# A change to a kernel

A Trainium2 kernel in raw Bass. Each change is traced through the code before it is run; then its result is given, and at the end why.

## The inputs

From the reference program:

~~~python
kernel_name = 'mk_gnn_preln_d1_gnn_r8_6da32f'
_drawn_inputs = setup_inputs
def setup_inputs(seed: int=0):
    np.random.seed(seed)
    _w = jnp.asarray
    def _rec_inputs():
        import jax
        import jax.numpy as jnp
        _gk = jax.random.key(seed)
        x = -0.0003713 + 1 * jax.random.normal(jax.random.fold_in(_gk, 1), (6250, 256), jnp.float32)
        _s = jax.random.randint(jax.random.fold_in(_gk, 2), (50000,), 0, 6250, jnp.int32)
        _d = jax.random.randint(jax.random.fold_in(_gk, 3), (50000,), 0, 6250, jnp.int32)
        _loop = jnp.arange(6250, dtype=jnp.int32)
        src = jnp.concatenate([_s, _d, _loop])
        dst = jnp.concatenate([_d, _s, _loop])
        _o = jnp.argsort(dst, stable=True)
        src = src[_o]
        dst = dst[_o]
        edge_attr_2 = -0.000414295 + 0.999828 * jax.random.normal(jax.random.fold_in(_gk, 12), (106250, 2), jnp.float32)
        node_vec1 = jax.random.uniform(jax.random.fold_in(_gk, 13), (6250, 1), jnp.float32, 0.0, 0.999957)
        return (x, src, dst, edge_attr_2, node_vec1)
    x, src, dst, edge_attr_2, node_vec1 = _rec_inputs()
    def _L0_gnn_setup():
        import jax, jax.numpy as jnp
        import numpy as np
        N_NODES = 6250
        N_EDGES = 100000
        D = 256
        EPS = 1e-08
        BN_EPS = 1e-05
        key = jax.random.key(seed)
        ks = jax.random.split(key, 11)
        return {'h': jax.random.normal(ks[0], (N_NODES, D), jnp.float32), 'eig': jax.random.normal(ks[1], (N_EDGES, 2), jnp.float32), 'snorm_n': jax.random.uniform(ks[2], (N_NODES, 1), jnp.float32), 'W1': jax.random.normal(ks[3], (2 * D, D), jnp.float32) * (1.0 / np.sqrt(2 * D)), 'b1': jnp.zeros((D,), jnp.float32), 'W2': jax.random.normal(ks[4], (4 * D, D), jnp.float32) * (1.0 / np.sqrt(4 * D)), 'b2': jnp.zeros((D,), jnp.float32), 'gamma': jnp.ones((D,), jnp.float32), 'beta': jnp.zeros((D,), jnp.float32), 'src': jax.random.randint(ks[5], (N_EDGES,), 0, N_NODES, jnp.int64 if jax.config.jax_enable_x64 else jnp.int32), 'dst': jax.random.randint(ks[6], (N_EDGES,), 0, N_NODES, jnp.int64 if jax.config.jax_enable_x64 else jnp.int32)}
    _L0_gnn_all = _L0_gnn_setup()
    _L0_gnn_in = {k: v for k, v in _L0_gnn_all.items() if k in ('W1', 'b1', 'W2', 'b2', 'gamma', 'beta')}
    del _L0_gnn_all
    return {'x': x, 'src': src, 'dst': dst, 'edge_attr_2': edge_attr_2, 'node_vec1': node_vec1, 'L0_gnn_W1': _L0_gnn_in['W1'], 'L0_gnn_b1': _L0_gnn_in['b1'], 'L0_gnn_W2': _L0_gnn_in['W2'], 'L0_gnn_b2': _L0_gnn_in['b2'], 'L0_gnn_gamma': _L0_gnn_in['gamma'], 'L0_gnn_beta': _L0_gnn_in['beta']}
def setup_inputs(seed=0):
    import zlib
    import numpy as np
    out = dict(_drawn_inputs(seed))
    spreads = {'L0_gnn_b1': (0.0, 0.292),
     'L0_gnn_b2': (0.0, 0.1),
     'L0_gnn_gamma': (1.0, 0.2),
     'L0_gnn_beta': (0.0, 0.1)}
    factors = {}
    for name, (base, spread) in spreads.items():
        noise = np.random.default_rng([zlib.crc32(name.encode()), seed]).standard_normal(out[name].shape)
        drawn = base * np.exp(spread * noise) if base else spread * noise
        out[name] = jnp.asarray(drawn.astype(out[name].dtype))
    for name, factor in factors.items():
        out[name] = (out[name] * factor).astype(out[name].dtype)
    return out
~~~

## The kernel

This version passes the check below. Parts that the changes do not touch are left out, as marked.

~~~python
from contextlib import ExitStack
import concourse.bass as bass
from concourse import mybir
F32 = mybir.dt.float32
I32 = mybir.dt.int32
U32 = mybir.dt.uint32
ALU = mybir.AluOpType
ACT = mybir.ActivationFunctionType
AX_X = mybir.AxisListType.X
P = 128
D = 256
HALVES = D // P
SUMS = 3
RUNS = 2
RUN_TILES = 2
TILES = RUNS * RUN_TILES
WINDOW = 21
COLS = 64
SEL = SUMS * WINDOW
RING = 3
GROUPS = 6
UNIT_RUNS = RING * RUNS
SUPER = 4
PARTS = HALVES + 1
PLANES = SUMS * PARTS
GEN_SEGS = 4
# ... lines 27 to 37 stand in the diff
NORM_EPS = 1e-5
SUM_EPS = 1e-8
def build(nc, x, src, dst, eig, snorm, W1, b1, W2, b2, gamma, beta, out):
    N = x.shape[0]
    E = src.shape[0]
    tiles = -(-E // P)
    groups = -(-tiles // TILES)
    slots = groups * TILES
    all_runs = groups * RUNS
    periods, rest = divmod(groups, GROUPS)
    margin = -(-N // (groups // RING))
    NB = 2 * margin
    AHEAD = 214
    W = AHEAD + NB
    units = 2 * periods + 2
    per_period = GROUPS * TILES
    last_nb = N - (periods * NB - margin)
    segs = periods + 2
    seg_first = AHEAD - margin - NB
    full, tail_rows = divmod(N, P)
    supers = full // SUPER
    chunks = full + 1
    rows_in = -(-slots // P)
    full_rb, rest_rows = divmod(E // P, P)
    tail_edges = E % P
    assert full % SUPER == 0 and tail_rows and 0 < rest < GROUPS and periods % 2 == 0 and 0 < last_nb <= NB
    assert rows_in == full_rb + 1 and all_runs <= 512 and HALVES * NB <= 512 and margin <= P and seg_first <= 0
    assert segs % GEN_SEGS == 0 and 16 * GEN_SEGS * slots < 65536
    assert W - NB >= margin and margin + seg_first + NB > 0
    h_dram = nc.dram_tensor("h_rows", [N, D], F32).ap()
    init_dram = nc.dram_tensor("first_sums", [segs + 1, P, PLANES, NB], F32).ap()
    ctx = ExitStack()
    with ctx:
# ... lines 71 to 76 left out
        xh = sb("xh", [P, chunks, D])
        y_t = sb("y_t", [P, HALVES, chunks * P])
        h_sb = y_t[:, :, :].rearrange("p h n -> p (h n)").rearrange("p (c n) -> p c n", n=D)
        acc = sb("acc", [P, 2, PLANES, W])
        ring = sb("ring", [P, RING * TILES, D + 1])
        grp = sb("grp", [P, D + 1])
        w1 = sb("w1", [P, 2 * HALVES, D])
        w2 = sb("w2", [P, 4 * HALVES, D])
# ... lines 85 to 106 left out
        h_rows = sb("h_rows_sb", [P, 2, D])
# ... lines 108 to 110 left out
        sn = sb("sn", [P, 2, NB])
        bn = sb("bn", [P, HALVES, periods + 1, 6])
        bases = sb("bases", [1, units, UNIT_RUNS], I32)
        seg_at = sb("seg_at", [1, segs], I32)
        seg_gen = sb("seg_gen", [1, segs], I32)
# ... lines 116 to 131 left out
        early_a = acc[:, 1, :, :].rearrange("p a n -> p (a n)")[:, 0:12 * (D + 1)].rearrange("p (t n) -> p t n", n=D + 1)
        early_b = flat[:, 0:16 * (D + 1)].rearrange("p (t n) -> p t n", n=D + 1)
        early_tiles = EARLY * TILES
        assert early_tiles == RING * TILES + 12 + 16
        hand = [thr[:, 0:D + 1].bitcast(F32), flat[:, 16 * (D + 1):17 * (D + 1)]]
# ... lines 137 to 141 left out
        def early(t):
            if t < RING * TILES:
                return ring[:, t, :]
            if t < RING * TILES + 12:
                return early_a[:, t - RING * TILES, :]
            return early_b[:, t - RING * TILES - 12, :]
        spare_first = EARLY + RING
        spare_end = spare_first + SPARE
        spare_in_slot = [sum(1 for g in range(spare_first, spare_end) if g % RING == k) for k in range(RING)]
        def in_spare(g):
            return isinstance(g, int) and spare_first <= g < spare_end
        def spare(g, t):
            return early_b[:, (g - spare_first) * TILES + t, :]
        assert SPARE * TILES == 16 and spare_end <= 3 * GROUPS
        first_in_slot = [g for k in range(RING) for g in range(EARLY, EARLY + RING) if g % RING == k]
        gen_sel = ring[:, 0:3, :].rearrange("p a n -> p (a n)")[:, 0:SUMS * NB].rearrange("p (v n) -> p v n", v=SUMS)
        gen_rows = ring[:, 4, 0:D]
# ... lines 159 to 161 left out
        gen_keep = acc[:, 1, :, 0:NB]
        bank = [ctx.enter_context(nc.psum_tensor(f"bank{k}", [P, 512], F32)) for k in range(8)]
        group_ps = [bank[k][:, 0:D + 1] for k in (0, 1)]
# ... lines 165 to 190 left out
        tables_set = sem("tables_set")
        x_loaded = sems("x_loaded", supers + 1)
# ... lines 193 to 197 left out
        h_stored = sem("h_stored")
        xh_steps = sem("xh_steps")
        gen_gathered = sems("gen_gathered", segs // GEN_SEGS)
# ... lines 201 to 214 left out
        gathered = sems("gathered", RING)
# ... lines 216 to 221 left out
        passed = sem("passed")
# ... lines 223 to 225 left out
        acc_loaded = sems("acc_loaded", 2)
        acc_shifted = sem("acc_shifted")
        rows_loaded = sem("rows_loaded")
        sn_loaded = sems("sn_loaded", 2)
        h_turned = sem("h_turned")
# ... lines 231 to 239 left out
        diff_ready = sem("diff_ready")
        abs_ready = sem("abs_ready")
        out_done = sem("out_done")
        blk_done = sem("blk_done")
        bn_steps = sem("bn_steps")
        bn_var = sem("bn_var")
        bn_root = sem("bn_root")
        bn_ready = sem("bn_ready")
        y_ready = sem("y_ready")
        y_turned = sem("y_turned")
        fin_ready = sem("fin_ready")
        out_stored = sem("out_stored")
        def super_of(s):
            return (SUPER, P) if s < supers else (1, tail_rows)
        pieces = [(0, 1), (1, 1), (2, 2)] + [(c, SUPER) for c in range(SUPER, full, SUPER)] + [(full, 1)]
        def piece_rows(c, n):
            return tail_rows if c == full else P
        def piece_view(t, c, n, by_rows):
            some = t[c * P:c * P + (n - 1) * P + piece_rows(c, n), :]
            return some.rearrange("(p c) n -> p c n", c=n) if by_rows else some.rearrange("(c p) n -> p c n", c=n)
        def super_rows(t, s):
            n, rows = super_of(s)
            return piece_view(t, s * SUPER, n, s > 0)
        def super_chunks(s):
            return slice(s * SUPER, s * SUPER + super_of(s)[0])
        def known(number, *values):
            return isinstance(number, int) and number in values
        def block_of(j):
            if known(j, 0):
                return 0, margin, margin
            if known(j, periods):
# ... lines 271 to 279 stand in the diff
        def hand_next(i, r):
            return (0, i + 1) if r < HAND_EVERY else (1, i + 2)
        def from_pool(i, r, q):
            groups_in_period = q // RING + 1 - first_in_slot[q % RING] // RING
            if not (isinstance(i, int) and (HAND_FIRST + CYCLE * i + r) * GROUPS + q < spare_end):
                groups_in_period -= spare_in_slot[q % RING]
            tiles = (2 * TILES * CYCLE) * i + TILES * (2 * (HAND_FIRST + r) + groups_in_period)
            if known(HAND_FIRST + CYCLE * i + r, periods) and q == rest - 1:
                tiles = tiles - (slots - edge_tiles)
            if q % RING == HAND_Q % RING:
                done = sum(1 for at in (0, HAND_EVERY) if r > at or (r == at and q >= HAND_Q))
                if isinstance(i, int):
                    tiles = tiles - max(0, 2 * i + done)
                else:
                    tiles = (2 * TILES * CYCLE - 2) * i + (TILES * (2 * (HAND_FIRST + r) + groups_in_period) - done)
            return 16 * tiles
        def has_hand(k, q, r):
            return q == HAND_Q and r % HAND_EVERY == 0 and not (isinstance(k, int) and (k < HAND_FIRST or k >= hand_end))
        assert rest == 4
        def edge_loop(engine, group, part, last_slots=((0, 1), (), (), (2, 3, 4, 5))):
            def period(i, r, n=GROUPS, adds_residual=False):
                k = CYCLE * i + (HAND_FIRST + r)
                b = (HAND_FIRST + r) % 2
                for q in range(n):
                    group(k, b, q, i, r, adds_residual)
                    if known(k, periods):
                        for p in last_slots[q]:
                            part(p, k - 1, 1 - b)
                    elif not known(k, 0):
                        part(q, k - 1, 1 - b)
            def static_period(k, n=GROUPS):
                i, r = divmod(k - HAND_FIRST, CYCLE)
                period(i, r, n, 2 <= k < HAND_FIRST)
            for k in range(HAND_FIRST):
                static_period(k)
            with engine.Fori(0, ADD_CYCLES) as i:
                for r in range(CYCLE):
                    period(i, r, adds_residual=True)
            with engine.Fori(ADD_CYCLES, cycles) as i:
                for r in range(CYCLE):
                    period(i, r)
            for k in range(HAND_FIRST + cycles * CYCLE, periods):
                static_period(k)
            static_period(periods, rest)
            for p in range(GROUPS):
                part(p, periods, 0)
        def carry_waits(engine):
            engine.sem_inc(waits_carried, 1)
        def fast(engine):
            engine.wait_ge(flag_ready, 1)
            return engine.value_load(flag[0:1, 0:1], min_val=0, max_val=1)
        block = ctx.enter_context(nc.Block())
        @block.sync
        def _(sp):
            def load_edges(a, to, loaded):
                sp.dma_start(to[:, 0:full_rb, :], a[0:full_rb * P * P].rearrange("(r t e) -> t r e", r=full_rb, t=P)
                             ).then_inc(loaded, 16)
            def load_edges_rest(a, to, loaded):
                sp.dma_start(to[0:rest_rows, full_rb, :],
                             a[full_rb * P * P:(full_rb * P + rest_rows) * P].rearrange("(t e) -> t e", e=P)
                             ).then_inc(loaded, 16)
                sp.dma_start(to[rest_rows:rest_rows + 1, full_rb, 0:tail_edges],
# ... lines 342 to 351 left out
                             eig[(full_rb * P + rest_rows) * P:E, :].rearrange("(t e) k -> t (e k)", t=1)
                             ).then_inc(eig_loaded, 16)
            load_edges(src, raw_i[0], src_loaded)
            sp.wait_ge(edges_cleared, 2)
            load_edges_rest(src, raw_i[0], src_loaded)
            for s in range(supers + 1):
                if s == 2:
                    load_edges(dst, raw_i[1], dst_loaded)
                    load_edges_rest(dst, raw_i[1], dst_loaded)
                if s == 5:
                    load_weights()
                n, rows = super_of(s)
                sp.dma_start(xh[0:rows, super_chunks(s), :], super_rows(x, s)).then_inc(x_loaded[s], 16)
            sp.wait_ge(acc_zeroed, 1)
            sp.dma_start(init_dram[0], acc[:, 0, :, 0:NB]).then_inc(gen_stored, 16)
            for s in range(supers + 1):
                n, rows = super_of(s)
                sp.wait_ge(h_ready, s + 1)
                sp.dma_start(super_rows(h_dram, s), h_sb[0:rows, super_chunks(s), :]).then_inc(h_stored, 16)
            sp.wait_ge(h_stored, 16 * (supers + 1))
            sp.wait_ge(gen_stored, 16)
            with sp.If(fast(sp) == 0):
                with sp.Fori(0, segs) as m:
                    sp.wait_ge(gen_kept, m + 2)
                    carry_waits(sp)
                    sp.dma_start(init_dram[bass.ds(m + 1, 1), :, :, :].rearrange("a p s n -> p (a s) n"), gen_keep
                                 ).then_inc(gen_stored, 16)
                sp.wait_ge(gen_stored, 16 * (segs + 1))
                for m, to in ((0, AHEAD - NB), (1, AHEAD)):
                    sp.dma_start(acc[:, 0, :, to:to + NB], init_dram[m + 1]).then_inc(gen_loaded, 16)
            sp.nop()
# ... lines 383 to 411 stand in the diff
                sp.dma_start(hand_idx[0:1, u, :], src[bass.ds(first, P)].rearrange("(a e) -> a e", a=1)
                             ).then_inc(hand_idx_loaded[u], 16)
            def hand_rows(u, part):
                for first in range(HAND_PARTS[part], HAND_PARTS[part + 1], HAND_REGS):
                    regs = hand_regs[0:min(HAND_REGS, HAND_PARTS[part + 1] - first)]
# ... lines 417 to 423 stand in the diff
                buf, use = hand_next(i, r)
                if not (isinstance(k, int) and not HAND_FIRST <= k + HAND_EVERY - part < hand_end):
                    if part == 0:
                        sp.wait_ge(hand_idx_loaded[buf], 16 * use)
                        if not known(k, HAND_FIRST - HAND_EVERY, HAND_FIRST):
                            sp.wait_ge(passed, (k - HAND_EVERY) * GROUPS + (HAND_Q + 1 + RING))
                        carry_waits(sp)
                    hand_rows(buf, part)
                if part == HAND_EVERY - 1 and not (isinstance(k, int) and k + HAND_EVERY + 1 >= hand_end):
# ... lines 433 to 447 stand in the diff
                rows = piece_rows(c, n)
                sp.wait_ge(fin_ready, i + 1)
                sp.dma_start(piece_view(out, c, n, c >= SUPER), xh[0:rows, c:c + n, :]).then_inc(out_stored, 16)
            sp.wait_ge(out_stored, 16 * len(pieces))
        @block.gpsimd
        def _(pool):
            pool.memset(raw_i[0][:, full_rb, :], 0).then_inc(edges_cleared, 1)
            pool.memset(raw_i[1][:, full_rb, :], -1).then_inc(edges_cleared, 1)
            pool.memset(eig_sb[:, full_rb, :], 0.0).then_inc(edges_cleared, 1)
            pool.memset(ident[:, :], 0.0).then_inc(consts, 1)
            pool.memset(ones[:, :], 1.0).then_inc(consts, 1)
            pool.memset(eps[:, :], NORM_EPS).then_inc(consts, 1)
            pool.wait_ge(consts, 3)
            pool.affine_select(out=ident[:, :], in_=ident[:, :], compare_op=ALU.not_equal, fill=1.0, base=0,
                               pattern=[[-1, P]], channel_multiplier=1).then_inc(consts, 1)
            pool.iota(nodes_iota[:, :].bitcast(I32), [[1, NB]], base=0, channel_multiplier=0).then_inc(consts, 1)
            paired = periods * GROUPS * RUNS
            pool.iota(thr[:, 0:paired], [[NB, periods], [0, GROUPS * RUNS]], base=-margin,
                      channel_multiplier=0).then_inc(thresholds, 1)
            pool.iota(thr[:, paired:all_runs], [[0, all_runs - paired]], base=periods * NB - margin,
                      channel_multiplier=0).then_inc(thresholds, 1)
            pool.iota(seg_gen[:, :], [[1, segs]], base=1, channel_multiplier=0).then_inc(thresholds, 1)
            pool.memset(ring[:, :, D], 1.0).then_inc(ring_ones, 1)
            pool.memset(early_a[:, :, D], 1.0).then_inc(early_ones, 1)
            pool.wait_ge(src_loaded, 16 * 3)
            pool.tensor_copy(raw_f[0], raw_i[0]).then_inc(edges_float, 1)
            def gather_early(g):
                for t in range(g * TILES, (g + 1) * TILES):
                    pool.indirect_dma_start(
                        out=early(t)[:, 0:D], out_offset=None, in_=x,
                        in_offset=bass.IndirectOffsetOnAxis(ap=edges_src[:, t:t + 1].bitcast(U32), axis=0),
                    ).then_inc(early_gathered[g], 16)
            pool.wait_ge(edges_copied, -(-rows_in // 4))
            for g in range(2 * RING):
# ... lines 482 to 491 left out
            for u in (0, 1):
                pool.memset(hand[u][:, D:D + 1], 1.0).then_inc(hand_ones, 1)
            pool.memset(early_b[:, :, D], 1.0).then_inc(early_ones, 1)
            for g in range(2 * RING, EARLY):
                gather_early(g)
            pool.wait_ge(h_stored, 16 * (supers + 1))
            with pool.If(fast(pool) == 0):
                for c in range(segs // GEN_SEGS):
                    with pool.Fori(0, GEN_SEGS * slots) as i:
# ... lines 501 to 503 left out
                        carry_waits(pool)
                        pool.indirect_dma_start(
                            out=gen_rows, out_offset=None, in_=h_dram,
                            in_offset=bass.IndirectOffsetOnAxis(ap=gen_idx.bitcast(U32), axis=0),
                        ).then_inc(gen_gathered[c], 16)
                pool.wait_ge(gen_kept, segs + 1)
                pool.memset(ring[:, :, D], 1.0).then_inc(ring_ones, 1)
                pool.wait_ge(ring_ones, 2)
            pool.nop()
            def free_after(g):
                if known(g, EARLY, EARLY + 1):
                    return g - EARLY + 2 + RING
                if known(g, EARLY + 2):
                    return 1 + RING
                if in_spare(g):
                    return g - spare_first + 2 * RING + 1 + RING
                if known(g, spare_end, spare_end + 1):
                    return g - spare_end + EARLY + 2 + RING
                if known(g, spare_end + 2):
                    return EARLY + 3 + RING
                return g + 1
            def group(k, b, q, i, r, adds_residual):
                g = k * GROUPS + q
                if isinstance(g, int) and g < EARLY:
# ... lines 528 to 530 left out
                pool.wait_ge(passed, free_after(g))
                carry_waits(pool)
                for t in range(TILES):
                    if has_hand(k, q, r) and t == HAND_T or isinstance(g, int) and g * TILES + t >= tiles:
                        continue
                    to = spare(g, t) if in_spare(g) else ring[:, q % RING * TILES + t, :]
                    pool.indirect_dma_start(
                        out=to[:, 0:D], out_offset=None, in_=h_dram,
                        in_offset=bass.IndirectOffsetOnAxis(
                            ap=idx[:, b, q * TILES + t:q * TILES + t + 1].bitcast(U32), axis=0),
                    ).then_inc(spare_gathered[g - spare_first] if in_spare(g) else gathered[q % RING], 16)
            edge_loop(pool, group, lambda p, j, b: None)
        @block.tensor
        def _(pe):
            pe.wait_ge(consts, 5)
            fill = 0
            for a in range(3):
                pe.wait_ge(edges_float, a + 1)
                for first in range(0, rows_in, 4):
                    if fill >= 4:
                        pe.wait_ge(edges_copied, fill - 3)
                    for r in range(first, min(first + 4, rows_in)):
                        rows = min(P, slots - r * P)
                        last = pe.transpose(bank[fill % 4][:, (r - first) * P:(r - first) * P + rows],
# ... lines 555 to 563 left out
            with pe.If(fast(pe) == 0):
                pe.sem_inc(gen_summed, 1)
                def gen_tile(c, i, first, last):
                    pe.wait_ge(gen_sel_ready, i + (c * GEN_SEGS * slots + 1))
                    pe.wait_ge(gen_gathered[c], 16 * (i + 1))
                    carry_waits(pe)
                    for h in range(HALVES):
                        rows = gen_rows[:, h * P:(h + 1) * P]
                        pe.matmul(bank[2 * h][:, 0:2 * NB], rows, gen_sel[:, 0:2, :].rearrange("p v n -> p (v n)"),
                                  start=first, stop=last, skip_group_check=True)
                        pe.matmul(bank[2 * h + 1][:, 0:NB], rows, gen_sel[:, 2, :], start=first, stop=last,
                                  skip_group_check=True)
                    for v in range(SUMS):
                        mm = pe.matmul(bank[4 + v][:, 0:NB], ones[:, :], gen_sel[:, v, :], start=first, stop=last,
                                       skip_group_check=True)
                    mm.then_inc(gen_summed, 1)
                for c in range(segs // GEN_SEGS):
                    with pe.Fori(0, GEN_SEGS) as m:
                        pe.wait_ge(gen_kept, m + (c * GEN_SEGS + 1))
                        carry_waits(pe)
# ... lines 584 to 587 left out
                pe.wait_ge(gen_kept, segs + 1)
                pe.wait_ge(ring_ones, 2)
            pe.nop()
            pe.sem_inc(passed, RING)
            def sum_group(k, q, i, r):
                g = k * GROUPS + q
# ... lines 594 to 596 left out
                was_early = isinstance(g, int) and g < EARLY
                if was_early:
                    pe.wait_ge(early_ready, g + 1)
                    if g == RING:
                        pe.wait_ge(early_ones, 1)
                    if g == 2 * RING:
                        pe.wait_ge(early_ones, 2)
                elif in_spare(g):
                    pe.wait_ge(spare_gathered[g - spare_first], 16 * TILES)
                else:
                    pe.wait_ge(gathered[q % RING], from_pool(i, r, q))
# ... lines 608 to 611 left out
                for v in range(RUN_TILES):
                    for u in range(RUNS):
# ... lines 614 to 616 left out
                        elif in_spare(g):
                            rows = spare(g, t)
                        elif by_hand and t == HAND_T:
                            rows = hand[buf]
                        else:
                            rows = ring[:, q % RING * TILES + t, :]
                        last = pe.matmul(group_ps[q % 2][u * COLS:(u + 1) * COLS, :], sel[:, q % 2, t, :],
                                         rows, start=(v == 0), stop=(v == RUN_TILES - 1), tile_position=(0, u * COLS), skip_group_check=True)
                last.then_inc(passed, 1)
            def turn_group(g, k):
# ... lines 627 to 629 left out
                to = turned_ps[k]
                for h in range(HALVES):
                    pe.transpose(to[:, h * P:(h + 1) * P], grp[:, h * P:(h + 1) * P], ident[:, :])
                pe.matmul(to[:, HALVES * P:PARTS * P], grp[:, D:D + 1].to_broadcast([P, P]), ident[:, :], start=True, stop=True,
                          skip_group_check=True).then_inc(grp_turned, 1)
            def dense(to, weights, c, of, w, start, stop):
                for ho in range(HALVES):
                    for h in range(HALVES):
                        last = pe.matmul(to[:, ho, 0:w], weights[:, c * HALVES + h, ho * P:(ho + 1) * P], of[:, h, :],
# ... lines 639 to 648 left out
            def product(p, j, b):
                start, off, w = block_of(j)
                sums_of = [acc[:, b, v * PARTS:v * PARTS + HALVES, off:off + w] for v in range(SUMS)]
                def a_product(v):
                    dense(a_ps[v], w1, 0, sums_of[v], w, True, True).then_inc(a_done, 1)
                if p == 0:
                    if not known(j, 0):
                        pe.wait_ge(diff_ready, j)
                    pe.wait_ge(rows_loaded, 16 * (j + 1 + (w > margin and w < NB)))
                    for h in range(HALVES):
                        for c in range(-(-w // margin)):
                            n = min(margin, w - c * margin)
                            last = pe.transpose(feat_ps[:, h, c * margin:c * margin + n],
                                                h_rows[0:n, c, h * P:(h + 1) * P], ident[0:n, 0:n])
                    last.then_inc(h_turned, 1)
# ... lines 664 to 668 left out
                if p == 2:
                    if known(j, periods):
                        pe.wait_ge(added, all_runs)
                    else:
                        pe.wait_ge(added, (j + 1) * (RUNS * GROUPS))
                    a_product(0)
                    a_product(1)
                if p == 3:
                    pe.wait_ge(b_ready, j + 1)
                    a_product(2)
                    if not known(j, 0):
                        pe.wait_ge(blk_done, j)
# ... lines 681 to 687 left out
                if p == GROUPS:
                    pe.wait_ge(abs_ready, j + 1)
                    add_out(3, sums_of[2], w, out_done)
            def group(k, b, q, i, r, adds_residual):
                g = k * GROUPS + q
# ... lines 693 to 697 left out
            def product_and_last(p, j, b):
                if known(p, 0) and known(j, periods):
                    product(0, j, b)
                    product(GROUPS, j - 1, 1 - b)
                    return
                if p == 0 and not known(j, 0):
                    product(GROUPS, j - 1, 1 - b)
# ... lines 705 to 709 left out
            product(GROUPS, periods, 0)
            for i, (first, n) in enumerate(pieces):
                rows = piece_rows(first, n)
# ... lines 713 to 715 left out
                for c in range(n):
                    m, every = (first * P + c, n) if first >= SUPER else ((first + c) * P, 1)
                    for h in range(HALVES):
                        last = pe.transpose(bank[2 * (i % 4) + c // 2][0:rows, c % 2 * D + h * P:c % 2 * D + (h + 1) * P],
# ... lines 720 to 722 left out
        def _(act):
            for v, to in ((b1, b1_t), (b2, b2_t), (gamma, gamma_t), (beta, beta_t)):
                act.dma_start(to[:, :], v.rearrange("(h p) -> p h", p=P)).then_inc(small_loaded, 16)
# ... lines 726 to 738 left out
            def take_edges(a, to):
                for i, first in enumerate(range(0, rows_in, 4)):
                    fill = a * (-(-rows_in // 4)) + i
                    m = min(4 * P, slots - first * P)
                    act.wait_ge(edges_turned, fill + 1)
                    act.activation(to[:, first * P:first * P + m], bank[fill % 4][:, 0:m], ACT.Copy
                                   ).then_inc(edges_copied, 1)
            def early_root(g):
                at = slice(g * TILES, (g + 1) * TILES)
                act.wait_ge(early_var, g + 1)
                act.activation(e_std[:, at], e_mv[:, at, 1], ACT.Sqrt, bias=eps[:, :]).then_inc(early_std, 1)
            def early_normal(g):
                act.wait_ge(early_scale, g + 1)
                for t in range(g * TILES, (g + 1) * TILES):
                    row = early(t)[:, 0:D]
                    last = act.activation(row, row, ACT.Relu, bias=e_shift[:, t:t + 1], scale=e_rstd[:, t:t + 1])
                last.then_inc(early_ready, 1)
            take_edges(0, edges_src)
            for s in range(supers + 1):
                root(s)
                if s == 4:
                    take_edges(1, edges_f[:, DST, :])
                if s == 7:
                    take_edges(2, edges_f[:, W_, :])
                    act.wait_ge(edges_copied, 3 * (-(-rows_in // 4)))
                    act.activation(edges_f[:, ABS_W, :], edges_f[:, W_, :], ACT.Abs).then_inc(edges_copied, 1)
                if s:
                    normal(s - 1)
                if s in EARLY_BESIDE:
                    g = EARLY_BESIDE[s]
                    early_root(g)
                    if g:
# ... lines 771 to 782 stand in the diff
                        early_root(g + LEAD)
            def part(p, j, b):
                start, off, w = block_of(j)
                if p == 0:
                    act.wait_ge(h_turned, j + 1)
                    if not known(j, 0):
# ... lines 789 to 794 stand in the diff
                        if not known(j, 0):
                            act.wait_ge(out_done, j)
                        act.activation(acc[:, 1 - b, :, 0:AHEAD], acc[:, b, :, NB:W], ACT.Copy).then_inc(acc_shifted, 1)
                    act.wait_ge(b_done, j + 1)
                    for h in range(HALVES):
                        last = act.activation(b_rows[:, h, 0:w], feat_ps[:, h, 0:w], ACT.Identity, bias=b1_t[:, h:h + 1])
                    last.then_inc(b_ready, 1)
                if p == 5:
                    act.wait_ge(diff_ready, j + 1)
                    diff = acc[:, b, 2 * PARTS:2 * PARTS + HALVES, off:off + w]
                    act.activation(diff, diff, ACT.Abs).then_inc(abs_ready, 1)
            edge_loop(act, group, part, ((0,), (1,), (), (5,)))
            act.wait_ge(bn_var, 1)
            act.activation(bn_std, bn_mv[:, :, 1], ACT.Sqrt, bias=eps[:, :]).then_inc(bn_root, 1)
            act.wait_ge(bn_ready, 1)
            for c, n in pieces:
                m = slice(c * P, (c + n - 1) * P + piece_rows(c, n))
                for h in range(HALVES):
                    last = act.activation(y_t[:, h, m], y_t[:, h, m], ACT.Relu, bias=bn_shift[:, h:h + 1],
                                          scale=bn_scale[:, h:h + 1])
                last.then_inc(y_ready, 1)
        @block.vector
        def _(dve):
            chained = [0]
            def link(ins):
                chained[0] += 1
                ins.then_inc(prep, 1)
                dve.wait_ge(prep, chained[0])
            rel = edges_f[:, REL, :]
            dve.memset(acc[:, 0, :, 0:NB], 0.0).then_inc(acc_zeroed, 1)
            dve.memset(acc[:, 0, :, NB:W], 0.0).then_inc(acc_zeroed, 1)
            dve.memset(seg_at[:, :], 0).then_inc(prep, 1)
# ... lines 827 to 833 left out
            def take_records():
                dve.wait_ge(base_spread, 1)
                link(dve.tensor_tensor(rel.rearrange("p (g t) -> p g t", t=RUN_TILES),
                                       edges_f[:, DST, :].rearrange("p (g t) -> p g t", t=RUN_TILES),
                                       bank[6][:, 0:all_runs].unsqueeze(2).to_broadcast([P, all_runs, RUN_TILES]), ALU.subtract))
# ... lines 839 to 856 left out
            def early_statistics(g):
                st = early_stats[:, g % 2]
                dve.wait_ge(early_gathered[g], 16 * TILES)
                for t in range(TILES):
                    last = dve.bn_stats(st[:, t, :], early(g * TILES + t)[:, 0:D])
# ... lines 862 to 866 left out
            def early_offset(g):
                at = slice(g * TILES, (g + 1) * TILES)
                dve.wait_ge(early_std, g + 1)
                dve.reciprocal(e_rstd[:, at], e_std[:, at]).then_inc(early_inv, 1)
                dve.wait_ge(early_var, g + 1)
                dve.wait_ge(early_inv, g + 1)
                dve.scalar_tensor_tensor(out=e_shift[:, at], in0=e_mv[:, at, 0], scalar=-1.0, in1=e_rstd[:, at],
# ... lines 874 to 898 left out
            for s in range(supers + 1):
# ... lines 900 to 918 left out
            inverse(supers)
            offset(supers)
            dve.wait_ge(edges_copied, 3 * (-(-rows_in // 4)) + 1)
            with dve.If(fast(dve) == 0):
# ... lines 923 to 931 left out
                dve.tensor_copy(seg_at[:, :], seg_gen[:, :])
                dve.tensor_single_scalar(gen_nodes, nodes_iota[:, :], float(seg_first - NB), ALU.add).then_inc(gen_steps, 1)
                with dve.Fori(0, segs) as m:
# ... lines 935 to 938 left out
                    with dve.Fori(0, slots) as t:
# ... lines 940 to 942 left out
                        dve.tensor_copy(gen_idx, edges_src[:, bass.ds(t, 1)]).then_inc(gen_steps, 1)
                        dve.tensor_copy(gen_words[:, REL + 2:REL + 4], edges_f[:, ABS_W:W_ + 1, bass.ds(t, 1)].rearrange(
                            "p v t -> p (v t)")).then_inc(gen_steps, 1)
                        dve.tensor_copy(gen_words[:, 0:1], edges_f[:, DST, bass.ds(t, 1)]).then_inc(gen_steps, 1)
# ... lines 947 to 965 left out
            dve.sem_inc(tables_set, 1)
            base_regs = [[dve.alloc_register(f"base{u}_{r}") for r in range(UNIT_RUNS)] for u in (0, 1)]
            def window(q, u):
                return dve.snap(base_regs[q // RING][q % RING * RUNS + u], min_val=0, max_val=W - WINDOW)
            def stage(k, b, n):
                dve.tensor_copy(idx[:, b, 0:n], edges_src[:, bass.ds(k * per_period, n)]).then_inc(idx_ready, 1)
            def select(k, q):
                g = k * GROUPS + q
                dve.wait_ge(passed, g + RING - 1)
                at = bass.ds(g * TILES, TILES)
                s = sel[:, q % 2, :, 0:SEL].rearrange("p t (v n) -> p t v n", v=SUMS)
                dve.tensor_tensor(s[:, :, 0, :], nodes_iota[:, 0:WINDOW].unsqueeze(1).to_broadcast([P, TILES, WINDOW]),
                                  rel[:, at].unsqueeze(2).to_broadcast([P, TILES, WINDOW]), ALU.is_equal).then_inc(sel_steps, 1)
                dve.wait_ge(sel_steps, g + 1)
                dve.tensor_tensor(s[:, :, 1:SUMS, :], s[:, :, 0:1, :].to_broadcast([P, TILES, 2, WINDOW]),
                                  edges_f[:, ABS_W:W_ + 1, at].rearrange("p v t -> p t v").unsqueeze(3).to_broadcast(
                                      [P, TILES, 2, WINDOW]), ALU.mult).then_inc(sel_ready, 1)
            def add(g, q, b):
                dve.wait_ge(grp_turned, g + 1)
                turned = turned_ps[q % 2].rearrange("p (h u c) -> p h u c", h=PARTS, u=RUNS)
                for u in range(RUNS):
                    nodes = bass.ds(window(q, u), WINDOW)
                    if u or not known(g, 0):
                        dve.wait_ge(added, RUNS * g + u)
                    to = acc[:, b, :, nodes].rearrange("p (v h) n -> p v h n", v=SUMS)
                    dve.tensor_tensor(to, to, turned[:, :, u, 0:SEL].rearrange("p h (v n) -> p v h n", v=SUMS), ALU.add
                                      ).then_inc(added, 1)
            STEPS = 9
            def step(j, n, ins):
                ins.then_inc(blk_steps, 1)
                dve.wait_ge(blk_steps, j * STEPS + n - (1 if known(j, periods) else 0))
            def value(v, spread, inverse_of, j, n, to, w):
                if v:
                    dve.wait_ge(val_ready, 2 * j + v)
                step(j, n, dve.tensor_tensor(spread_b[:, :, 0:w], b_rows[:, :, 0:w],
                                             spread.unsqueeze(1).to_broadcast([P, HALVES, w]), ALU.mult))
                dve.wait_ge(a_done, 3 * j + v + 1)
                step(j, n + 1, dve.tensor_tensor(spread_b[:, :, 0:w], spread_b[:, :, 0:w], a_ps[v][:, :, 0:w], ALU.add))
                return dve.tensor_tensor(to, spread_b[:, :, 0:w],
                                         inverse_of.unsqueeze(1).to_broadcast([P, HALVES, w]), ALU.mult)
            def finish(j, b):
                start, off, w = block_of(j)
                nodes = bass.ds(start, w)
                dve.wait_ge(sn_loaded[b], 16 * (j // 2 + 1) if isinstance(j, int) else 8 * (j + (2 - b)))
                dve.wait_ge(out_done, j + 1)
                if known(j, 0):
                    dve.wait_ge(h_stored, 16 * (supers + 1))
                for h in range(HALVES):
                    last = dve.scalar_tensor_tensor(out=y_t[:, h, nodes], in0=out_ps[:, h, 0:w], scalar=b2_t[:, h:h + 1],
                                                    in1=sn[:, b, 0:w], op0=ALU.add, op1=ALU.mult)
                step(j, STEPS, last)
                for h in range(HALVES):
                    last = dve.bn_stats(bn[:, h, bass.ds(j, 1), :].rearrange("p a k -> p (a k)"), y_t[:, h, nodes])
                last.then_inc(blk_done, 1)
            def part(p, j, b):
                start, off, w = block_of(j)
                to = [acc[:, b, v * PARTS:v * PARTS + HALVES, off:off + w] for v in range(SUMS)]
                deg, weight_abs, weight = [acc[:, b, v * PARTS + HALVES, off:off + w] for v in range(SUMS)]
                inv_deg, inv_abs = inv[:, 0, 0:w], inv[:, 1, 0:w]
                if p == 1:
                    if known(j, periods):
                        dve.wait_ge(added, all_runs)
                    else:
                        dve.wait_ge(added, (j + 1) * (RUNS * GROUPS))
                    if not known(j, 0, periods):
# ... lines 1031 to 1035 left out
                    if known(j, periods):
# ... lines 1037 to 1041 left out
                    if known(j, periods):
                        finish(j - 1, 1 - b)
                if p == 2:
                    dve.wait_ge(rows_ready, j + 1)
                    dve.wait_ge(b_ready, j + 1)
                    value(0, deg, inv_deg, j, 2, to[0], w).then_inc(val_ready, 1)
                if p == 3:
                    value(1, weight_abs, inv_abs, j, 4, to[1], w).then_inc(val_ready, 1)
                if p == 4:
                    step(j, 8, value(2, weight, inv_abs, j, 6, to[2], w))
                    dve.tensor_tensor(to[2], to[2], h_blk[:, :, 0:w], ALU.subtract).then_inc(diff_ready, 1)
            def add_residual(c):
                rows = tail_rows if known(c, full) else P
                to = xh[0:rows, bass.ds(c, 1), :]
                dve.tensor_tensor(to, to, h_sb[0:rows, bass.ds(c, 1), :], ALU.add).then_inc(xh_steps, 1)
            half = full // 2
            adding = HAND_FIRST + ADD_CYCLES * CYCLE - 2
            late_adds = HAND_FIRST + cycles * CYCLE
            assert full == 2 * half and late_adds + half - adding < periods - 1
            def group(k, b, q, i, r, adds_residual):
                g = k * GROUPS + q
                if q % RING == 0:
                    n = min(RING, rest - q) * RUNS if known(k, periods) else UNIT_RUNS
                    a = 2 * k + q // RING
                    dve.reg_load(base_regs[q // RING][0:n], bases[0:1, bass.ds(a, 1), 0:n].rearrange("p a k -> p (a k)"))
                if q >= 2:
                    if q == 2:
                        if not known(k, 0):
                            dve.wait_ge(acc_shifted, k)
                            dve.wait_ge(acc_loaded[b], 16 * ((k + b) // 2) if isinstance(k, int) else 8 * (k + b))
                    add(k * GROUPS + q - 2, q - 2, b)
                elif not known(k, 0):
                    add(k * GROUPS + q - 2, GROUPS + q - 2, 1 - b)
                if known(k, periods) and q == rest - 1:
                    part(4, periods - 1, 1)
                    for m in (q - 1, q):
                        add(k * GROUPS + m, m, b)
                else:
                    select(k, q + 1)
                if q == (0 if known(k, 2) else 2) and not known(k, 0, 1, periods):
                    stage(k + 1, 1 - b, rest * TILES if known(k, periods - 1) else per_period)
                if isinstance(g, int) and g + LEAD - 1 < EARLY:
# ... lines 1084 to 1086 left out
                if q == 0:
                    if known(k, 2):
                        dve.wait_ge(h_ready, supers + 1)
# ... lines 1090 to 1092 left out
                    elif isinstance(k, int) and k >= late_adds and k - late_adds + adding < half:
                        add_residual(k - late_adds + adding)
                        add_residual(k - late_adds + adding + half)
                    elif known(k, periods - 2):
# ... lines 1097 to 1102 left out
            edge_loop(dve, group, part, ((0,), (1,), (2, 3), ()))
            finish(periods, 0)
# ... lines 1105 to 1109 left out
            dve.wait_ge(blk_done, periods + 1)
# ... lines 1111 to 1119 left out
            for i, (first, n) in enumerate(pieces):
                rows = piece_rows(first, n)
                dve.wait_ge(y_turned, i + 1)
                for c in range(0, n, 2):
                    m = min(2, n)
                    to = xh[0:rows, first + c:first + c + m, :]
                    last = dve.tensor_tensor(to, to, bank[2 * (i % 4) + c // 2][0:rows, 0:m * D].rearrange(
# ... lines 1127 to 1145 left out
~~~

## The check

Each version is built for the chip and then run in the instruction-level simulator with its race detector on. The run must end, and the outputs must be finite and agree with the reference within bounds. A version can fail by a data race, a semaphore race, a deadlock, NaN or inf, wrong values, a read of memory that it has not written, or a refusal by the build. The simulator fills memory that was never written with NaN and refuses most reads of bytes that still belong to an earlier tile.

## Change 1, to the kernel above

~~~diff
--- before.py
+++ after.py
@@ -27,11 +27,12 @@
 EARLY = 10
 SPARE = 4
 HAND_Q, HAND_T = 3, 1
-HAND_REGS = 16
+HAND_REGS = 32
+ROW_PARTS = 2
 HAND_FIRST = 5
-HAND_EVERY = 3
-ADD_CYCLES = 3
-HAND_PARTS = (0, 43, 86, P)
+HAND_EVERY = 2
+ADD_CYCLES = 5
+HAND_PARTS = (0, 64, P)
 LEAD = 6
 EARLY_BESIDE = {5: 0, 7: 1, 8: 2, 9: 3, 10: 4, 11: 5}
 REL, DST, ABS_W, W_ = 0, 1, 2, 3
@@ -271,9 +272,9 @@
                 return periods * NB - margin, 0, last_nb
             return j * NB - margin, 0, NB
         CYCLE = 2 * HAND_EVERY
-        cycles = (periods - HAND_FIRST) // CYCLE
+        cycles = (periods - HAND_FIRST) // CYCLE - 1
         edge_tiles = -(-E // P)
-        hand_end = HAND_FIRST + cycles * CYCLE + HAND_EVERY + 1
+        hand_end = periods
         assert HAND_Q % RING == 0 and CYCLE % 2 == 0 and hand_end <= periods and HAND_FIRST % 2
         def hand_use(i, r):
             return (1 if r == 0 else 0), i + 1
@@ -383,29 +384,6 @@
             sp.wait_ge(tables_set, 1)
             for w, to in ((W1, w1), (W2, w2)):
                 sp.dma_start(to[:, :, :], w.rearrange("(k p) n -> p k n", p=P)).then_inc(w_loaded, 16)
-            def load_acc(m, b, to):
-                at = sp.value_load(seg_at[0:1, m:m + 1] if isinstance(m, int) else seg_at[0:1, bass.ds(m, 1)],
-                                   min_val=0, max_val=segs)
-                sp.dma_start(acc[:, b, :, to:to + NB],
-                             init_dram[bass.ds(at, 1), :, :, :].rearrange("a p s n -> p (a s) n")).then_inc(acc_loaded[b], 16)
-            def load_rows(j, b):
-                start, _, w = block_of(j)
-                if not known(j, 0):
-                    sp.wait_ge(h_turned, j)
-                    carry_waits(sp)
-                if w == NB:
-                    sp.dma_start(h_rows[0:margin, :, :], h_dram[bass.ds(start, NB), :].rearrange("(c p) n -> p c n", c=2)
-                                 ).then_inc(rows_loaded, 16)
-                else:
-                    for c in range(-(-w // margin)):
-                        n = min(margin, w - c * margin)
-                        sp.dma_start(h_rows[0:n, c, :], h_dram[start + c * margin:start + c * margin + n, :]
-                                     ).then_inc(rows_loaded, 16)
-                if not known(j, 0, 1):
-                    sp.wait_ge(blk_done, j - 1)
-                    carry_waits(sp)
-                sp.dma_start(sn[:, b, 0:w], snorm[bass.ds(start, w), :].rearrange("n k -> k n").to_broadcast([P, w])
-                             ).then_inc(sn_loaded[b], 16)
             hand_regs = [sp.alloc_register(f"hand{n}") for n in range(HAND_REGS)]
             def hand_load_idx(k, u):
                 first = (k * (GROUPS * TILES) + (HAND_Q * TILES + HAND_T)) * P
@@ -417,7 +395,8 @@
                     sp.reg_load(regs, hand_idx[0:1, u, first:first + len(regs)])
                     for n, reg in enumerate(regs):
                         row = sp.snap(reg, min_val=0, max_val=N - 1)
-                        sp.dma_start(hand[u][first + n:first + n + 1, 0:D], h_dram[bass.ds(row, 1), :]
+                        sp.dma_start(hand[u][first + n:first + n + 1, 0:D].rearrange("a (s e) -> a s e", s=ROW_PARTS),
+                                     h_dram[bass.ds(row, 1), :].rearrange("a (s e) -> a s e", s=ROW_PARTS)
                                      ).then_inc(hand_gathered[u], 16)
             def hand_part(k, i, r):
                 part = r % HAND_EVERY
@@ -433,15 +412,7 @@
                     hand_load_idx(k + HAND_EVERY + 1, 1 - buf)
             sp.wait_ge(hand_ones, 2)
             def group(k, b, q, i, r, adds_residual):
-                if q == 2:
-                    load_rows(k, b)
-                    if known(k, 0):
-                        sp.wait_ge(passed, RING + GROUPS)
-                        load_acc(2, 1, AHEAD)
-                    elif not known(k, periods):
-                        sp.wait_ge(acc_shifted, k)
-                        carry_waits(sp)
-                        load_acc(k + 2, 1 - b, AHEAD)
+                if q == 0:
                     hand_part(k, i, r)
             edge_loop(sp, group, lambda p, j, b: None)
             for i, (c, n) in enumerate(pieces):
@@ -771,12 +742,48 @@
                         early_normal(g - 1)
             normal(supers)
             act.wait_ge(small_loaded, 64)
+            act.wait_ge(h_stored, 16 * (supers + 1))
+            act.wait_ge(tables_set, 1)
+            def load_acc(m, b, to):
+                at = act.value_load(seg_at[0:1, m:m + 1] if isinstance(m, int) else seg_at[0:1, bass.ds(m, 1)],
+                                   min_val=0, max_val=segs)
+                act.dma_start(acc[:, b, :, to:to + NB],
+                             init_dram[bass.ds(at, 1), :, :, :].rearrange("a p s n -> p (a s) n")).then_inc(acc_loaded[b], 16)
+            def load_rows(j):
+                start, _, w = block_of(j)
+                if not known(j, 0):
+                    act.wait_ge(h_turned, j)
+                    carry_waits(act)
+                if w == NB:
+                    act.dma_start(h_rows[0:margin, :, :], h_dram[bass.ds(start, NB), :].rearrange("(c p) n -> p c n", c=2)
+                                 ).then_inc(rows_loaded, 16)
+                else:
+                    for c in range(-(-w // margin)):
+                        n = min(margin, w - c * margin)
+                        act.dma_start(h_rows[0:n, c, :], h_dram[start + c * margin:start + c * margin + n, :]
+                                     ).then_inc(rows_loaded, 16)
+            def load_sn(j, b):
+                start, _, w = block_of(j)
+                if not known(j, 0, 1):
+                    act.wait_ge(blk_done, j - 1)
+                    carry_waits(act)
+                act.dma_start(sn[:, b, 0:w], snorm[bass.ds(start, w), :].rearrange("n k -> k n").to_broadcast([P, w])
+                             ).then_inc(sn_loaded[b], 16)
+            load_rows(0)
             def group(k, b, q, i, r, adds_residual):
                 g = k * GROUPS + q
                 act.wait_ge(passed, g + RING + 1)
                 if not known(g, 0):
                     act.wait_ge(grp_turned, g)
                 act.activation(grp[:, :], group_ps[q % 2], ACT.Copy).then_inc(grp_kept, 1)
+                if q == 2:
+                    load_sn(k, b)
+                    if not known(k, 0, periods):
+                        act.wait_ge(acc_shifted, k)
+                        carry_waits(act)
+                        load_acc(k + 2, 1 - b, AHEAD)
+                if known(k, 0) and q == GROUPS - 1:
+                    load_acc(2, 1, AHEAD)
                 if isinstance(g, int) and g + LEAD - 1 < EARLY:
                     early_normal(g + LEAD - 1)
                     if g + LEAD < EARLY:
@@ -789,6 +796,8 @@
                         act.wait_ge(diff_ready, j)
                         act.wait_ge(h_used, j)
                     act.activation(h_blk[:, :, 0:w], feat_ps[:, :, 0:w], ACT.Copy).then_inc(h_copied, 1)
+                    if not known(j, periods):
+                        load_rows(j + 1)
                 if p == 1:
                     if not known(j, periods):
                         act.wait_ge(added, (j + 1) * (RUNS * GROUPS))
~~~

### Trace

1. The diff, hunk by hunk.
 - Constants: `HAND_REGS` 32, `ROW_PARTS` 2, `HAND_EVERY` 2, `ADD_CYCLES` 5, `HAND_PARTS` (0, 64, 128).
 - `cycles` loses one and `hand_end = periods`.
 - `load_acc` and `load_rows` leave the SP queue (buffers `acc`, `h_rows`, `sn`; semaphores `acc_loaded`, `rows_loaded`, `sn_loaded`).
 - The row DMA into `hand[u]` is split into two pieces of 128 elements.
 - SP `group` only calls `hand_part`, now at q == 0.
 - ACT gains two waits, `load_acc`, `load_rows` and `load_sn`, plus calls at q == 2, at q == 5 of period 0, and in `part` p == 0.

2. Sizes. N = 6250 and E = 106250 give tiles 831, groups 208, slots 832, periods 34, rest 4, margin 91, NB 182, W 396, segs 36. Before: `CYCLE` 6, cycles 4, `hand_end` 33. After: `CYCLE` 4, cycles 7 - 1 = 6, loop periods 5 to 28, static 29 to 33, `hand_end` 34. The assert `hand_end <= periods` reads 34 <= 34 and holds.

3. Are the residual additions still complete? Static periods 2 to 4 flag 3 and the first loop flags 20, which is 23. `adding` = 5 + 20 - 2 = 23, `late_adds` = 29, so period 29 adds chunks 23 and 47. The assert 29 + 24 - 23 = 30 < 33 holds. The first printed late branch covers the last pair; lines 1090 to 1092 are left out.

4. Does the `gathered` count follow the new hand cadence? `has_hand` is true at r = 0 and r = 2 with q = 3: periods 5, 7, 9, ..., 33. `from_pool` subtracts 2 per cycle plus `done` over (0, HAND_EVERY). At period 3, i = -1, r = 2, q = 3 gives max(0, -2 + 2) = 0; at period 5, q = 3 it gives 1. This matches the tile that Pool skips, so it closes.

5. Moved `load_rows`. `load_rows(0)` is issued after `act.wait_ge(h_stored, 16 * (supers + 1))`, so `h_dram` is written. `load_rows(j + 1)` waits for `h_turned` at j + 1, which PE raises on the last transpose that reads `h_rows`. ACT itself has just copied `feat_ps` made by that transpose, so this neither stalls nor overwrites live rows.

6. Moved `load_sn`. At period k, q = 2 it waits for `blk_done >= k - 1`. DVE runs `finish(k - 2)` inside `part(1, k - 1)`, which belongs to period k, q = 1. Its `out_done` comes from PE's `product(GROUPS, k - 2)` at p = 0, whose `abs_ready` ACT issued in period k - 1, p = 5. No cycle through ACT's q = 2 position appears in the printed lines.

7. Moved `load_acc`. The new call stands at period 0, q = 5; the removed `sp.wait_ge(passed, RING + GROUPS)` asked for 9. ACT has just waited for `passed >= g + RING + 1` = 9 in the same group, so the early rows that alias `acc[:, 1]` are consumed. For later k, `acc_shifted >= k` is raised by ACT's own p == 1 step after q = 1 of period k, ahead of q = 2. The explicit wait covers completion. `seg_at` is read after `tables_set`; the index peaks at 35 of 36.

8. Row DMA legality: `hand[u][row, 0:256]` viewed as [1, 2, 128] keeps dim 0 as the partition, and both sides match. The Trainium skill's page on DMA says the semaphore still reaches 16 in full whichever number of engines takes part, so `hand_gathered` counts are unchanged.

9. Does the index prefetch count survive the new cycle? The lines are `if part == HAND_EVERY - 1 and not (isinstance(k, int) and k + HAND_EVERY + 1 >= hand_end):` and `hand_load_idx(k + HAND_EVERY + 1, 1 - buf)`. There is an upper bound but no lower bound.
 - Before: k = 0 has divmod(-5, 6) = (-1, 1), part 1 of 0 to 2, no load. k = 1 has r = 2, loads period 5 into buffer 1. k = 4 has r = 5, loads period 8 into buffer 0.
 - After: k = 0 has divmod(-5, 4) = (-2, 3), so part = 1 = HAND_EVERY - 1. `hand_next(-2, 3)` is (1, 0), so it loads the indices of period 3 into buffer 0, and `hand_idx_loaded[0]` goes to 16.
 - k = 1: (-1, 0), part 0, target 3 is below 5, nothing.
 - k = 2: (-1, 1), buf 0, loads period 5 into buffer 1.
 - k = 3: (-1, 2), buf 1, use 1, waits for `hand_idx_loaded[1] >= 16`, which is right.
 - k = 4: (-1, 3), gathers the second half, then loads period 7 into buffer 0: the second increment, 32 when landed.

10. What orders the reader of that second load? At k = 5, i = 0, r = 0, `hand_next` gives (0, 1) and SP runs `sp.wait_ge(hand_idx_loaded[0], 16 * 1)`. The unwanted load of k = 0 already satisfies 16. The other wait, on `passed`, is skipped because `known(k, 3, 5)` includes 5. SP then does `sp.reg_load(regs, hand_idx[0:1, 0, 0:32])` while the DMA issued at the end of k = 4 may still be writing those bytes.

11. Does something else on SP hold k = 5 back? The old `group` waited on `h_turned`, `blk_done` and `acc_shifted` each period; the diff removes these, and q = 1 to 5 now do nothing. The read follows the DMA's issue directly. The same skill page puts a fixed cost near 2 µs on a DMA and says only the full increment means that the data has landed, so issue order gives nothing.

12. Does the lag heal? At k = 9 the wait is 32, met by the load of k = 4, while the period-9 read needs the third increment of buffer 0 issued at k = 8. Every use of buffer 0 is one load early. In addition the k = 0 and k = 4 DMAs both write `hand_idx[0:1, 0, :]` with no wait on `hand_idx_loaded[0]` between them. Stale indices would stay within 0 to N - 1, so the consequence without a detector would be wrong rows.

13. Weighing. The waits that are printed show no fault in the moved ACT loads. The fault is the extra prefetch at period 0, and behind it a register load beside an in-flight DMA write. It is present on every schedule and is met by SP at period 5, ahead of any output comparison. The same surplus also leaves the count of 16 ambiguous, a semaphore race as second choice. The forecast is a data race on `hand_idx`.

Verdict before the run: it fails with a data race (chance of passing: 4 in 100).

### Result

The version failed with a semaphore race.

~~~text
SemaphoreRace: SP (I-17982) waits for semaphore $183 hand_idx_loaded0 >= 16, which can be met by SP (I-146) (incremented it to 16) and also by SP (I-1050) (incremented it to 32): on hardware the wait may pass after either.
~~~

## Trying a fix

Steps 9 and 10 found it. SP's I-17982 is the period-5 wait on `hand_idx_loaded0` for 16; likely I-146 is the surplus load of period 0 and I-1050 the wanted one of period 4. The prefetch needs the missing lower bound, `HAND_FIRST`.

~~~diff
--- before.py
+++ after.py
@@ -409,5 +409,5 @@
                         carry_waits(sp)
                     hand_rows(buf, part)
-                if part == HAND_EVERY - 1 and not (isinstance(k, int) and k + HAND_EVERY + 1 >= hand_end):
+                if part == HAND_EVERY - 1 and not (isinstance(k, int) and not HAND_FIRST <= k + HAND_EVERY + 1 < hand_end):
                     hand_load_idx(k + HAND_EVERY + 1, 1 - buf)
             sp.wait_ge(hand_ones, 2)
~~~

Period 0 now targets 3, below 5, and loads nothing. Periods 2, 4, 6 and 8 load for 5, 7, 9 and 11 into buffers 1, 0, 1, 0, so the waits for 16, 16, 32 and 32 each name their own load. No count elsewhere changes. The remaining risk is a second fault in the loads moved to ACT, chiefly the ordering of `init_dram` before `load_acc`, which rests on left-out lines; it seems the smaller likelihood. Chance of passing: 77 in 100.

The patched version passed the check.

The pass confirms that the lower bound removes the fault and that the check finds no other in the version, the loads moved to ACT included, whose order behind `init_dram` the forecast left to left-out lines. It was not run on a chip. The patch cures the fault: it adds no wait and gives up no overlap and no part of the change, since period 3 has no hand tile. No hunk was tested alone.

## Why change 1 failed

A wait for a count is safe from an increment that it did not count, and that could stand in for a counted one, only if that increment is ordered after the wait, or after the increments that the wait counted. Being issued later than the counted load is not enough. SP issues both loads of buffer 0 before the wait of period 5, with no wait on `hand_idx_loaded[0]` between them.

Before the change the cadence protected these lines. With `HAND_EVERY = 3` the static periods before the loop with part 2 are k = 1 and 4, whose targets are 5 and 8, so the upper bound alone was enough.

On a chip the early pass could let `reg_load` read period 3's indices for period 7 (not run); the Trainium skill's DMA page says that data has landed only once that DMA's full increment has arrived.

The trace in hindsight. Steps 9 to 12 reached the cause and the right counts. Step 10 was false in saying that the wait on `passed` is skipped: period 5 runs inside the `Fori` loop, where `k` is not an int, so `known` is false and SP waits there for `passed` >= 25. Step 11's "The read follows the DMA's issue directly" is false for the same reason, though that wait counts PE's groups and does not order the load of k = 4.

Step 13 went wrong in the class. It put "a data race on `hand_idx`" first and called the ambiguous count a "second choice", so it ranked the memory access ahead of the wait. Step 10 had already written that the load of k = 0 "already satisfies 16" while a later load lifts the same semaphore. The wait precedes the `reg_load` on SP, so it is also met before the suspect read.

The `reg_load` of `hand_idx` beside the write of k = 4 is the same fault; whether the detector would report it is not run. The patched version has neither, since buffer 0's first load is then that of k = 4, and the k = 5 wait for 16 covers it.

To carry over. When a change alters the cadence of a prefetch, list the prologue trips that now satisfy its modulo test, and count each buffer's increments against its first wait. If a surplus load leaves one wait satisfiable by two increments, and the one not counted is ordered neither after the wait nor after the one counted, forecast a semaphore race ahead of the data race behind that wait.
